# Layer-normalised latent cross-attention followed by a top-4 mixture-of-experts layer

A Trainium2 kernel in raw Bass, and a series of changes to it. Each change is traced through the code, then its result is given.

The kernel normalises `X`, builds the absorbed attention matrices `M` and `N` once, and then runs attention over `T` = 8 tiles of 128 rows. While tile `t` does its scores and softmax, the same pass finishes tile `t - 1`: output projection, residual, second norm, and routing to the top 4 of 16 experts. A last loop over `E` = 16 experts computes gate, up and down projections and adds the weighted results into `X`. The tensor engine writes eight PSUM banks, the scalar and vector engines evacuate them, gpsimd builds `BD` and the reciprocal square roots, and the sync engine issues the DMAs. Every hand-over between engines, and between dependent vector instructions, is a counted semaphore wait.

## The inputs

The reference program's inputs, by name, type and shape:

~~~text
x: float32 [16, 64, 256]
ctx_512: float32 [16, 64, 64]
L0_xattn_Wq: float32 [2048, 256]
L0_xattn_w_kc_q: float32 [16, 128, 192]
L0_xattn_w_kc_kv: float32 [16, 128, 64]
L0_xattn_W_qr: float32 [16, 192, 64]
L0_xattn_W_kr: float32 [16, 64, 64]
L0_xattn_Wo: float32 [256, 2048]
L0_ffn_router_w: float32 [16, 256]
L0_ffn_expert_bias: float32 [16]
L0_ffn_gate_proj: float32 [16, 256, 224]
L0_ffn_up_proj: float32 [16, 256, 224]
L0_ffn_down_proj: float32 [16, 224, 256]
~~~

## The kernel

This version passes the check below.

~~~python
from contextlib import ExitStack
import numpy as np
import concourse.bass as bass
from concourse import mybir
F32 = mybir.dt.float32
U32 = mybir.dt.uint32
ALU = mybir.AluOpType
ACT = mybir.ActivationFunctionType
AX = mybir.AxisListType
P = 128
B, S, D = 16, 64, 256
L, DC = 64, 64
H, K, CQ, R = 16, 128, 192, 64
E, F, TOPK = 16, 224, 4
T = B * S // P
IC = D // P
FH = F // 2
NP = H // 2
EPS = 1e-5
def build(nc, x, ctxd, rope_c, rope_s, wqrT, wkrT, kcqT_a, kcqT_b, wq, kckv, woT,
          rwT, bias, wgu, wd, ident, half, iota, out):
    with ExitStack() as es:
        def sb(name, shape, dt=F32):
            return es.enter_context(nc.sbuf_tensor(name, shape, dt))
        def sem(name):
            return es.enter_context(nc.semaphore(name))
        X = sb("X", [P, T, D])
        XN = sb("XN", [P, T, D])
        XNT = sb("XNT", [P, IC, T * P])
        KVD = sb("KVD", [P, B, DC])
        RC = sb("RC", [P, DC])
        RS = sb("RS", [P, DC])
        HALF = sb("HALF", [P, 2])
        KR = sb("KR", [P, B, DC])
        KT1 = sb("KT1", [P, B, DC])
        KVT = sb("KVT", [P, B, L])
        BD = sb("BD", [P, 2, P])
        WQR = sb("WQR", [R, H, CQ])
        WKR = sb("WKR", [R, H, DC])
        WORK = sb("WORK", [P, 2 * H * K])
        KCA = WORK[:, 0:H * K].rearrange("p (h k) -> p h k", h=H)
        KCB = WORK[0:CQ - P, H * K:].rearrange("p (h k) -> p h k", h=H)
        STAGE = sb("STAGE", [P, 2 * H * D])
        WQ = STAGE[:, 0:H * D].rearrange("p (h i) -> p h i", h=H)
        WO = STAGE[:, H * D:].rearrange("p (h i) -> p h i", h=H)
        WD = STAGE[0:FH, :].rearrange("p (e c i) -> p e c i", e=E, c=2)
        KCKV = sb("KCKV", [P, H, DC])
        CA = sb("CA", [P, H, DC])
        CB = sb("CB", [CQ - P, H, DC])
        EK = sb("EK", [P, H, DC])
        M = sb("M", [P, IC, H, DC])
        N = sb("N", [P, NP, D])
        GD = sb("GD", [P, NP, 2, P])
        PR = WORK[:, 0:1024].rearrange("p (b q l) -> p b q l", b=2, q=NP)
        PT = WORK[:, 1024:2048].rearrange("p (b n) -> p b n", b=2)
        CT = WORK[:, 2048:3072].rearrange("p (q n) -> p q n", q=NP)
        MX = sb("MX", [P, 2, NP])
        SM = sb("SM", [P, 2, NP])
        RI = sb("RI", [P, 2, NP])
        ST6 = sb("ST6", [P, T, 6])
        MV = sb("MV", [P, T, 2])
        VE = sb("VE", [P, T])
        RSTD = sb("RSTD", [P, T])
        ST62 = sb("ST62", [P, 6])
        MV2 = sb("MV2", [P, 2])
        VE2 = sb("VE2", [P, 1])
        RSTD2 = sb("RSTD2", [P, 1])
        MH = sb("MH", [P, 1])
        XN2 = sb("XN2", [P, D])
        XN2T = XN[:, :, :].rearrange("p t i -> p (t i)").rearrange("p (c n) -> p c n", c=IC)
        XN2C = sb("XN2C", [P, IC, P])
        RW = sb("RW", [P, IC, E])
        BI = sb("BI", [P, E])
        IDN = sb("IDN", [P, P])
        IOTA = sb("IOTA", [P, E])
        LG = sb("LG", [P, E])
        M8 = sb("M8", [P, 8])
        I8 = sb("I8", [P, 8], U32)
        I4F = sb("I4F", [P, TOPK])
        D4 = sb("D4", [P, TOPK])
        W4 = sb("W4", [P, TOPK])
        S4 = sb("S4", [P, 1])
        R4 = sb("R4", [P, 1])
        OH = sb("OH", [P, E, TOPK])
        OW = sb("OW", [P, E, TOPK])
        WT = sb("WT", [P, T, E])
        WGU = sb("WGU", [P, E, IC, 2 * F])
        SG = WORK[:, 3072:3072 + 2 * F].rearrange("p (b f) -> p b f", b=2)
        AC = WORK[:, 3584:3584 + 2 * F].rearrange("p (b f) -> p b f", b=2)
        ACT_T = CA[0:FH, :, :].rearrange("p h d -> p (h d)")[:, 0:4 * P].rearrange("p (b c n) -> p b c n", b=2, c=2)
        bank = [es.enter_context(nc.psum_tensor(f"bank{i}", [P, 512], F32)) for i in range(8)]
        ld = {n: sem(f"ld_{n}") for n in ("x", "kv", "const", "qr", "kc0", "kc1", "wq0", "wq1", "kckv", "wo0", "wo1",
                                          "router", "wgu", "wd")}
        absorb_done = sem("absorb_done")
        setup = sem("setup")
        ln_stats, ln_aggr, ln_eps, ln_rstd, ln_done = (sem(n) for n in ("ln_stats", "ln_aggr", "ln_eps", "ln_rstd", "ln_done"))
        ropa, ropb, ropc = sem("rope_cos"), sem("rope_sin"), sem("rope_done")
        xt_done, xt_evac = sem("xt_done"), sem("xt_evac")
        kvt_done, kvt_evac = sem("kvt_done"), sem("kvt_evac")
        c_done, c_evac = sem("c_done"), sem("c_evac")
        ek_done, ek_evac = sem("ek_done"), sem("ek_evac")
        m_done, m_evac = sem("m_done"), sem("m_evac")
        n_done, n_evac = sem("n_done"), sem("n_evac")
        g_done, g_evac_a, g_evac_v = sem("g_done"), sem("g_evac_act"), sem("g_evac_dve")
        s_done, max_done, sub_done, exp_done = sem("s_done"), sem("max_done"), sem("sub_done"), sem("exp_done")
        sum_done, rcp_done, norm_done = sem("sum_done"), sem("rcp_done"), sem("norm_done")
        pt_done, pt_evac = sem("pt_done"), sem("pt_evac")
        bd_ready = sem("bd_ready")
        ctx_done, ctx_evac = sem("ctx_done"), sem("ctx_evac")
        out_done, x1_done = sem("out_done"), sem("x1_done")
        l2_stats, l2_aggr, l2_eps, l2_rstd, l2_done = (sem(n) for n in ("l2_stats", "l2_aggr", "l2_eps", "l2_rstd", "l2_done"))
        xt2_done, xt2_evac, xt2_kept = sem("xt2_done"), sem("xt2_evac"), sem("xt2_kept")
        lg_done, lg_read, rt = sem("lg_done"), sem("lg_read"), sem("router_step")
        top_exp, xtra, wt_done = sem("top_exp"), sem("weights_step"), sem("weights_done")
        gu_done, silu_done, act_done = sem("gu_done"), sem("silu_done"), sem("act_done")
        at_done, at_evac = sem("at_done"), sem("at_evac")
        y_done, y_added = sem("y_done"), sem("y_added")
        stored = sem("stored")
        block = es.enter_context(nc.Block())
        @block.sync
        def _(sp):
            sp.dma_start(X[:, :, :], x).then_inc(ld["x"], 16)
            sp.dma_start(KVD[:, :, :], ctxd).then_inc(ld["kv"], 16)
            for dst, src in ((RC, rope_c), (RS, rope_s), (IDN, ident), (HALF, half)):
                sp.dma_start(dst[:, :], src).then_inc(ld["const"], 16)
            sp.dma_start(WQR[:, :, :], wqrT).then_inc(ld["qr"], 16)
            sp.dma_start(WKR[:, :, :], wkrT).then_inc(ld["qr"], 16)
            for g in range(2):
                h = slice(8 * g, 8 * g + 8)
                sp.dma_start(KCA[:, h, :], kcqT_a[:, h, :]).then_inc(ld[f"kc{g}"], 16)
                sp.dma_start(KCB[:, h, :], kcqT_b[:, h, :]).then_inc(ld[f"kc{g}"], 16)
            for g in range(2):
                sp.dma_start(WQ[:, 8 * g:8 * g + 8, :], wq[:, 8 * g:8 * g + 8, :]).then_inc(ld[f"wq{g}"], 16)
            sp.dma_start(KCKV[:, :, :], kckv).then_inc(ld["kckv"], 16)
            for g in range(2):
                sp.dma_start(WO[:, 8 * g:8 * g + 8, :], woT[:, 8 * g:8 * g + 8, :]).then_inc(ld[f"wo{g}"], 16)
            for dst, src in ((RW, rwT),):
                sp.dma_start(dst[:, :, :], src).then_inc(ld["router"], 16)
            for dst, src in ((BI, bias), (IOTA, iota)):
                sp.dma_start(dst[:, :], src).then_inc(ld["router"], 16)
            sp.dma_start(WGU[:, :, :, :], wgu).then_inc(ld["wgu"], 16)
            sp.wait_ge(m_done, 4)
            sp.wait_ge(n_done, 4)
            sp.dma_start(WD, wd).then_inc(ld["wd"], 16)
            sp.wait_ge(y_added, E * T)
            sp.dma_start(out, X[:, :, :]).then_inc(stored, 16)
            sp.wait_ge(stored, 16)
        @block.gpsimd
        def _(gp):
            gp.memset(MH[:, :], -0.5).then_inc(setup, 1)
            gp.memset(GD[:, :, :, :], 0.0).then_inc(setup, 1)
            gp.wait_ge(ld["kv"], 16)
            gp.wait_ge(ld["const"], 64)
            hd = DC // 2
            for lo in (0, hd):
                src = hd - lo
                gp.tensor_tensor(KT1[:, :, lo:lo + hd], KVD[:, :, src:src + hd],
                                 RS[:, lo:lo + hd].unsqueeze(1).to_broadcast([P, B, hd]), ALU.mult).then_inc(ropa, 1)
            gp.tensor_tensor(KR[:, :, :], KVD[:, :, :], RC[:, :].unsqueeze(1).to_broadcast([P, B, DC]),
                             ALU.mult).then_inc(ropa, 1)
            gp.wait_ge(ropa, 3)
            gp.tensor_tensor(KR[:, :, :], KR[:, :, :], KT1[:, :, :], ALU.add).then_inc(ropc, 1)
            gp.wait_ge(setup, 2)
            gp.wait_ge(ln_eps, 1)
            gp.tensor_tensor(RSTD[:, :], VE[:, :], MH[:, :].to_broadcast([P, T]), ALU.pow).then_inc(ln_rstd, 1)
            gp.wait_ge(ropc, 1)
            def tile(t, first=False):
                if not first:
                    gp.wait_ge(ctx_done, 2 * t)
                gp.tensor_tensor(BD[:, :, :].rearrange("p b (c d) -> p b c d", c=2),
                                 KR[:, bass.ds(2 * t, 2), :].unsqueeze(2).to_broadcast([P, 2, 2, DC]),
                                 HALF[:, :].unsqueeze(1).unsqueeze(3).to_broadcast([P, 2, 2, DC]),
                                 ALU.mult).then_inc(bd_ready, 1)
            def keep(t):
                gp.wait_ge(xt2_evac, t + 1)
                gp.tensor_copy(XN2T[:, :, bass.ts(t, P)], XN2C[:, :, :]).then_inc(xt2_kept, 1)
            def rstd2(t):
                gp.wait_ge(l2_eps, t + 1)
                gp.tensor_tensor(RSTD2[:, :], VE2[:, :], MH[:, :], ALU.pow).then_inc(l2_rstd, 1)
            tile(0, first=True)
            with gp.Fori(1, T) as t:
                tile(t)
                rstd2(t - 1)
                keep(t - 1)
            rstd2(T - 1)
            keep(T - 1)
        @block.scalar
        def _(act):
            def evac(dst, src):
                return act.activation(dst, src, ACT.Copy)
            for q in range(4):
                act.wait_ge(xt_done, q + 1)
                evac(XNT[:, :, 2 * q * P:(2 * q + 2) * P],
                     bank[q][:, :].rearrange("p (c n) -> p c n", c=IC)).then_inc(xt_evac, 1)
            for q in range(2):
                act.wait_ge(kvt_done, q + 1)
                evac(KVT[:, 8 * q:8 * q + 8, :],
                     bank[4 + q][:, :].rearrange("p (b l) -> p b l", b=8)).then_inc(kvt_evac, 1)
            for g in range(2):
                h = slice(8 * g, 8 * g + 8)
                act.wait_ge(c_done, g + 1)
                evac(CA[:, h, :], bank[g][:, :].rearrange("p (h d) -> p h d", h=8)).then_inc(c_evac, 1)
                evac(CB[:, h, :], bank[2 + g][0:CQ - P, :].rearrange("p (h d) -> p h d", h=8)).then_inc(c_evac, 1)
            for g in range(2):
                act.wait_ge(ek_done, g + 1)
                evac(EK[:, 8 * g:8 * g + 8, :],
                     bank[4 + g][:, :].rearrange("p (h d) -> p h d", h=8)).then_inc(ek_evac, 1)
            for g in range(4):
                act.wait_ge(m_done, g + 1)
                evac(M[:, :, 4 * g:4 * g + 4, :],
                     bank[6 + g % 2][:, :].rearrange("p (c h d) -> p c h d", c=IC, h=4)).then_inc(m_evac, 1)
            for j in range(4):
                act.wait_ge(n_done, j + 1)
                evac(N[:, 2 * j:2 * j + 2, :], bank[j][:, :].rearrange("p (h o) -> p h o", h=2)).then_inc(n_evac, 1)
            act.wait_ge(setup, 2)
            def g_half(t, g, first=False):
                act.wait_ge(g_done, 2 * t + g + 1)
                if not first:
                    act.wait_ge(s_done, 2 * t)
                evac(GD[0:64, 4 * g:4 * g + 4, :, 0:64],
                     bank[g][0:64, :].rearrange("p (q b s) -> p q b s", q=4, b=2)).then_inc(g_evac_a, 1)
            def exp(t, b):
                act.wait_ge(sub_done, 2 * t + b + 1)
                act.activation(PR[:, b, :, :], PR[:, b, :, :], ACT.Exp).then_inc(exp_done, 1)
            def pt(t, b, first=False):
                act.wait_ge(pt_done, 2 * t + b + 1)
                if not first:
                    act.wait_ge(ctx_done, 2 * t + b - 1)
                evac(PT[:, b, :], bank[2 + b][:, :]).then_inc(pt_evac, 1)
            def xt2(t, first=False):
                act.wait_ge(xt2_done, t + 1)
                if not first:
                    act.wait_ge(xt2_kept, t)
                    act.wait_ge(lg_done, t)
                evac(XN2C[:, :, :], bank[6][:, 0:IC * P].rearrange("p (c n) -> p c n", c=IC)).then_inc(xt2_evac, 1)
            def top(t):
                act.wait_ge(rt, 6 * t + 2)
                act.activation(D4[:, :], D4[:, :], ACT.Exp, accum_out=S4[:, :]).then_inc(top_exp, 1)
            def tile(t, first=False, last=False):
                exp(t, 0)
                exp(t, 1)
                pt(t, 0, first)
                if not last:
                    g_half(t + 1, 0)
                pt(t, 1, first)
                if not last:
                    g_half(t + 1, 1)
                if not first:
                    xt2(t - 1)
                    top(t - 1)
            g_half(0, 0, True)
            g_half(0, 1, True)
            tile(0, first=True)
            with act.Fori(1, T - 1) as t:
                tile(t)
            tile(T - 1, last=True)
            xt2(T - 1)
            top(T - 1)
            def expert(e, first=False):
                for t in range(T + 1):
                    if t < T:
                        act.wait_ge(gu_done, T * e + t + 1)
                        if not first or t >= 2:
                            act.wait_ge(act_done, T * e + t - 1)
                        act.activation(SG[:, t % 2, :], bank[t % 2][:, 0:F], ACT.Silu).then_inc(silu_done, 1)
                    if t > 0:
                        u = t - 1
                        act.wait_ge(at_done, T * e + u + 1)
                        if not first or u >= 2:
                            act.wait_ge(y_done, T * e + u - 1)
                        evac(ACT_T[:, u % 2, :, :],
                             bank[2 + u % 2][0:FH, 0:2 * P].rearrange("p (c n) -> p c n", c=2)).then_inc(at_evac, 1)
            expert(0, True)
            with act.Fori(1, E) as e:
                expert(e)
        @block.vector
        def _(dve):
            dve.wait_ge(ld["x"], 16)
            for t in range(T):
                dve.bn_stats(ST6[:, t, :], X[:, t, :]).then_inc(ln_stats, 1)
            for t in range(T):
                dve.wait_ge(ln_stats, t + 1)
                dve.bn_aggr(MV[:, t, :], ST6[:, t, :]).then_inc(ln_aggr, 1)
            dve.wait_ge(ln_aggr, T)
            dve.tensor_scalar(VE[:, :], MV[:, :, 1], EPS, None, ALU.add).then_inc(ln_eps, 1)
            dve.wait_ge(ln_rstd, 1)
            for t in range(T):
                dve.tensor_scalar(XN[:, t, :], X[:, t, :], MV[:, t, 0:1], RSTD[:, t:t + 1],
                                  ALU.subtract, ALU.mult).then_inc(ln_done, 1)
            dve.wait_ge(setup, 2)
            def g_half(t, g, first=False):
                dve.wait_ge(g_done, 2 * t + g + 1)
                if not first:
                    dve.wait_ge(s_done, 2 * t)
                dve.tensor_copy(GD[64:128, 4 * g:4 * g + 4, :, 64:128],
                                bank[g][64:128, :].rearrange("p (q b s) -> p q b s", q=4, b=2)).then_inc(g_evac_v, 1)
            def scores(t, b, first=False):
                u = 2 * t + b
                sc = bank[2 + b][:, :].rearrange("p (q l) -> p q l", q=NP)
                dve.wait_ge(s_done, u + 1)
                dve.tensor_reduce(MX[:, b, :], sc, AX.X, ALU.max).then_inc(max_done, 1)
                dve.wait_ge(max_done, u + 1)
                if not first:
                    dve.wait_ge(pt_done, u - 1)
                dve.tensor_tensor(PR[:, b, :, :], sc, MX[:, b, :].unsqueeze(2).to_broadcast([P, NP, L]),
                                  ALU.subtract).then_inc(sub_done, 1)
            def norm(t, b):
                u = 2 * t + b
                dve.wait_ge(exp_done, u + 1)
                dve.tensor_reduce(SM[:, b, :], PR[:, b, :, :], AX.X, ALU.add).then_inc(sum_done, 1)
                dve.wait_ge(sum_done, u + 1)
                dve.reciprocal(RI[:, b, :], SM[:, b, :]).then_inc(rcp_done, 1)
                dve.wait_ge(rcp_done, u + 1)
                dve.tensor_tensor(PR[:, b, :, :], PR[:, b, :, :], RI[:, b, :].unsqueeze(2).to_broadcast([P, NP, L]),
                                  ALU.mult).then_inc(norm_done, 1)
            def latent(t, b, first=False):
                dve.wait_ge(ctx_done, 2 * t + b + 1)
                if not first:
                    dve.wait_ge(out_done, t)
                dve.tensor_copy(CT[:, :, 64 * b:64 * b + 64],
                                bank[4][:, :].rearrange("p (q s) -> p q s", q=NP)).then_inc(ctx_evac, 1)
            def wait_alone(s, n):
                dve.wait_ge(setup, 2)
                dve.wait_ge(s, n)
            def residual(t):
                dve.wait_ge(out_done, t + 1)
                xt = X[:, bass.ds(t, 1), :].rearrange("p a i -> p (a i)")
                dve.tensor_tensor(xt, bank[5][:, 0:D], xt, ALU.add).then_inc(x1_done, 1)
                wait_alone(x1_done, t + 1)
                dve.bn_stats(ST62[:, :], xt).then_inc(l2_stats, 1)
                wait_alone(l2_stats, t + 1)
                dve.bn_aggr(MV2[:, :], ST62[:, :]).then_inc(l2_aggr, 1)
                dve.wait_ge(l2_aggr, t + 1)
                dve.tensor_scalar(VE2[:, :], MV2[:, 1:2], EPS, None, ALU.add).then_inc(l2_eps, 1)
            def norm2(t, first=False):
                dve.wait_ge(l2_rstd, t + 1)
                if not first:
                    dve.wait_ge(xt2_done, t)
                xt = X[:, bass.ds(t, 1), :].rearrange("p a i -> p (a i)")
                dve.tensor_scalar(XN2[:, :], xt, MV2[:, 0:1], RSTD2[:, :], ALU.subtract, ALU.mult).then_inc(l2_done, 1)
            def router(t):
                r = 6 * t
                dve.wait_ge(lg_done, t + 1)
                dve.tensor_tensor(LG[:, :], bank[7][:, 0:E], BI[:, :], ALU.add).then_inc(lg_read, 1)
                wait_alone(lg_read, t + 1)
                dve.max(M8[:, :], LG[:, :]).then_inc(rt, 1)
                dve.wait_ge(rt, r + 1)
                dve.tensor_scalar(D4[:, :], M8[:, 0:TOPK], M8[:, 0:1], None, ALU.subtract).then_inc(rt, 1)
                dve.max_index(I8[:, :], M8[:, :], LG[:, :]).then_inc(rt, 1)
                dve.wait_ge(rt, r + 3)
                dve.tensor_copy(I4F[:, :], I8[:, 0:TOPK]).then_inc(rt, 1)
                dve.wait_ge(rt, r + 4)
                dve.tensor_tensor(OH[:, :, :], IOTA[:, :].unsqueeze(2).to_broadcast([P, E, TOPK]),
                                  I4F[:, :].unsqueeze(1).to_broadcast([P, E, TOPK]), ALU.is_equal).then_inc(rt, 1)
                dve.wait_ge(top_exp, t + 1)
                dve.reciprocal(R4[:, :], S4[:, :]).then_inc(rt, 1)
                dve.wait_ge(rt, r + 6)
                dve.tensor_scalar(W4[:, :], D4[:, :], R4[:, :], None, ALU.mult).then_inc(xtra, 1)
                dve.wait_ge(xtra, 2 * t + 1)
                dve.tensor_tensor(OW[:, :, :], OH[:, :, :], W4[:, :].unsqueeze(1).to_broadcast([P, E, TOPK]),
                                  ALU.mult).then_inc(xtra, 1)
                dve.wait_ge(xtra, 2 * t + 2)
                dve.tensor_reduce(WT[:, bass.ds(t, 1), :].rearrange("p a e -> p (a e)"), OW[:, :, :], AX.X,
                                  ALU.add).then_inc(wt_done, 1)
                dve.wait_ge(wt_done, t + 1)
            def tile(t, first=False, last=False):
                scores(t, 0, first)
                scores(t, 1, first)
                if not first:
                    residual(t - 1)
                norm(t, 0)
                norm(t, 1)
                if not first:
                    norm2(t - 1)
                if not last:
                    g_half(t + 1, 0)
                latent(t, 0, first)
                if not last:
                    g_half(t + 1, 1)
                if not first:
                    router(t - 1)
                latent(t, 1, first)
            dve.wait_ge(ld["router"], 48)
            g_half(0, 0, True)
            g_half(0, 1, True)
            tile(0, first=True)
            with dve.Fori(1, T - 1) as t:
                tile(t)
            tile(T - 1, last=True)
            residual(T - 1)
            norm2(T - 1)
            router(T - 1)
            def expert(e, first=False):
                for t in range(T + 2):
                    if t < T:
                        dve.wait_ge(silu_done, T * e + t + 1)
                        if not first or t >= 2:
                            dve.wait_ge(at_done, T * e + t - 1)
                        dve.tensor_tensor(AC[:, t % 2, :], SG[:, t % 2, :], bank[t % 2][:, F:2 * F], ALU.mult).then_inc(act_done, 1)
                    if t > 1:
                        u = t - 2
                        dve.wait_ge(y_done, T * e + u + 1)
                        if not first:
                            dve.wait_ge(y_added, T * (e - 1) + u + 1)
                        dve.scalar_tensor_tensor(X[:, u, :], bank[4 + u % 2][:, 0:D],
                                                 WT[:, u, bass.ds(e, 1)] if not first else WT[:, u, 0:1],
                                                 X[:, u, :], ALU.mult, ALU.add).then_inc(y_added, 1)
            expert(0, True)
            with dve.Fori(1, E) as e:
                expert(e)
        @block.tensor
        def _(pe):
            pe.wait_ge(ld["const"], 64)
            for t in range(T):
                pe.wait_ge(ln_done, t + 1)
                for c in range(IC):
                    last = pe.transpose(bank[t // 2][:, c * 2 * P + (t % 2) * P:c * 2 * P + (t % 2 + 1) * P],
                                        XN[:, t, c * P:(c + 1) * P], IDN[:, :])
                if t % 2:
                    last.then_inc(xt_done, 1)
            pe.wait_ge(ld["qr"], 32)
            for g in range(2):
                pe.wait_ge(xt_evac, 4)
                for h in range(8 * g, 8 * g + 8):
                    o = slice((h % 8) * DC, (h % 8 + 1) * DC)
                    pe.matmul(bank[g][:, o], WQR[:, h, 0:P], WKR[:, h, :], start=True, stop=True)
                    last = pe.matmul(bank[2 + g][0:CQ - P, o], WQR[:, h, P:CQ], WKR[:, h, :], start=True, stop=True)
                last.then_inc(c_done, 1)
            pe.wait_ge(ropc, 1)
            for b in range(B):
                last = pe.matmul(bank[4 + b // 8][0:64, (b % 8) * L:(b % 8 + 1) * L], KR[0:64, b, :], IDN[0:64, 0:64],
                                 start=True, stop=True)
                last = pe.matmul(bank[4 + b // 8][64:128, (b % 8) * L:(b % 8 + 1) * L], KR[64:128, b, :],
                                 IDN[64:128, 64:128], start=True, stop=True)
                if b % 8 == 7:
                    last.then_inc(kvt_done, 1)
            for g in range(2):
                pe.wait_ge(ld[f"kc{g}"], 32)
                pe.wait_ge(c_evac, 2 * g + 2)
                pe.wait_ge(kvt_evac, g + 1)
                for h in range(8 * g, 8 * g + 8):
                    o = bank[4 + g][:, (h % 8) * DC:(h % 8 + 1) * DC]
                    pe.matmul(o, KCA[:, h, :], CA[:, h, :], start=True, stop=False)
                    last = pe.matmul(o, KCB[:, h, :], CB[:, h, :], start=False, stop=True)
                last.then_inc(ek_done, 1)
            for g in range(4):
                pe.wait_ge(ld[f"wq{g // 2}"], 16)
                pe.wait_ge(ek_evac, g // 2 + 1)
                if g >= 2:
                    pe.wait_ge(m_evac, g - 1)
                for h in range(4 * g, 4 * g + 4):
                    for c in range(IC):
                        o = (c * 4 + h % 4) * DC
                        last = pe.matmul(bank[6 + g % 2][:, o:o + DC], WQ[:, h, c * P:(c + 1) * P], EK[:, h, :],
                                         start=True, stop=True)
                last.then_inc(m_done, 1)
            pe.wait_ge(ld["kckv"], 16)
            for j in range(4):
                pe.wait_ge(ld[f"wo{j // 2}"], 16)
                pe.wait_ge(c_evac, 4)
                for p2 in range(2):
                    for h2 in range(2):
                        h = 4 * j + 2 * p2 + h2
                        last = pe.matmul(bank[j][64 * p2:64 * p2 + 64, h2 * D:(h2 + 1) * D], KCKV[:, h, :], WO[:, h, :],
                                         start=True, stop=True)
                last.then_inc(n_done, 1)
            def queries(t, g, first=False):
                if not first:
                    pe.wait_ge(g_evac_a, 2 * t + g - 1)
                    pe.wait_ge(g_evac_v, 2 * t + g - 1)
                for q in range(4):
                    for c in range(IC):
                        h = 8 * g + 2 * q
                        last = pe.matmul(bank[g][:, q * P:(q + 1) * P],
                                         M[:, c, h:h + 2, :].rearrange("p h d -> p (h d)"),
                                         XNT[:, c, bass.ts(t, P)], start=(c == 0), stop=(c == IC - 1))
                last.then_inc(g_done, 1)
            def scores(t, b, first=False):
                pe.wait_ge(g_evac_a, 2 * t + 2)
                pe.wait_ge(g_evac_v, 2 * t + 2)
                if not first:
                    pe.wait_ge(pt_evac, 2 * t + b - 1)
                for q in range(NP):
                    last = pe.matmul(bank[2 + b][:, q * L:(q + 1) * L], GD[:, q, b, :],
                                     KVT[:, bass.ds(2 * t + b, 1), :].rearrange("p a l -> p (a l)"),
                                     start=True, stop=True)
                last.then_inc(s_done, 1)
            def transposed(t, b):
                pe.wait_ge(norm_done, 2 * t + b + 1)
                for j in range(4):
                    last = pe.transpose(bank[2 + b][:, j * P:(j + 1) * P],
                                        PR[:, b, 2 * j:2 * j + 2, :].rearrange("p q l -> p (q l)"), IDN[:, :])
                last.then_inc(pt_done, 1)
            def attend(t, b, first=False):
                pe.wait_ge(pt_evac, 2 * t + b + 1)
                pe.wait_ge(bd_ready, t + 1)
                if not first or b:
                    pe.wait_ge(ctx_evac, 2 * t + b)
                pe.matmul(bank[4][:, :], BD[:, b, :], PT[:, b, :], start=True, stop=True).then_inc(ctx_done, 1)
            def project(t, first=False):
                pe.wait_ge(ctx_evac, 2 * t + 2)
                if not first:
                    pe.wait_ge(x1_done, t)
                for q in range(NP):
                    last = pe.matmul(bank[5][:, 0:D], CT[:, q, :], N[:, q, :], start=(q == 0), stop=(q == NP - 1))
                last.then_inc(out_done, 1)
            def route(t, first=False):
                pe.wait_ge(l2_done, t + 1)
                if not first:
                    pe.wait_ge(xt2_evac, t)
                for c in range(IC):
                    last = pe.transpose(bank[6][:, c * P:(c + 1) * P], XN2[:, c * P:(c + 1) * P], IDN[:, :])
                last.then_inc(xt2_done, 1)
            def logits(t, first=False):
                pe.wait_ge(xt2_evac, t + 1)
                if not first:
                    pe.wait_ge(lg_read, t)
                for c in range(IC):
                    last = pe.matmul(bank[7][:, 0:E], XN2C[:, c, :], RW[:, c, :],
                                     start=(c == 0), stop=(c == IC - 1))
                last.then_inc(lg_done, 1)
            def tile(t, first=False, last=False):
                scores(t, 0, first)
                scores(t, 1, first)
                if not first:
                    project(t - 1, False)
                transposed(t, 0)
                if not last:
                    queries(t + 1, 0)
                attend(t, 0, first)
                transposed(t, 1)
                if not first:
                    route(t - 1, False)
                if not last:
                    queries(t + 1, 1)
                if not first:
                    logits(t - 1, False)
                attend(t, 1, first)
            pe.wait_ge(m_evac, 4)
            pe.wait_ge(n_evac, 4)
            pe.wait_ge(ld["router"], 48)
            queries(0, 0, True)
            queries(0, 1, True)
            tile(0, first=True)
            with pe.Fori(1, T - 1) as t:
                tile(t)
            tile(T - 1, last=True)
            project(T - 1)
            route(T - 1)
            logits(T - 1)
            pe.wait_ge(ld["wgu"], 16)
            pe.wait_ge(ld["wd"], 16)
            pe.wait_ge(xt2_kept, T)
            def expert(e, first=False):
                for t in range(T + 2):
                    if t < T:
                        if not first or t >= 2:
                            pe.wait_ge(act_done, T * e + t - 1)
                        for c in range(IC):
                            w = WGU[:, 0, c, :] if first else WGU[:, bass.ds(e, 1), c, :].rearrange("p a f -> p (a f)")
                            last = pe.matmul(bank[t % 2][:, 0:2 * F], XN2T[:, c, t * P:(t + 1) * P], w,
                                             start=(c == 0), stop=(c == IC - 1))
                        last.then_inc(gu_done, 1)
                    if 1 <= t <= T:
                        u = t - 1
                        pe.wait_ge(act_done, T * e + u + 1)
                        if not first or u >= 2:
                            pe.wait_ge(at_evac, T * e + u - 1)
                        for c in range(2):
                            last = pe.transpose(bank[2 + u % 2][0:FH, c * P:(c + 1) * P],
                                                AC[:, u % 2, c * FH:(c + 1) * FH], IDN[:, :])
                        last.then_inc(at_done, 1)
                    if t > 1:
                        u = t - 2
                        pe.wait_ge(at_evac, T * e + u + 1)
                        if not first or u >= 2:
                            pe.wait_ge(y_added, T * e + u - 1)
                        for c in range(2):
                            w = WD[:, 0, c, :] if first else WD[:, bass.ds(e, 1), c, :].rearrange("p a f -> p (a f)")
                            last = pe.matmul(bank[4 + u % 2][:, 0:D], ACT_T[:, u % 2, c, :], w,
                                             start=(c == 0), stop=(c == 1))
                        last.then_inc(y_done, 1)
            expert(0, True)
            with pe.Fori(1, E) as e:
                expert(e)
_OUT = ((B, S, D), "float32")
def kernel(**inputs):
    import concourse.bacc as bacc
    from concourse.bass_utils import run_bass_kernel_spmd
    a = {k: np.asarray(v) for k, v in inputs.items()}
    def w(name):
        return a["L0_xattn_" + name]
    def f(name):
        return a["L0_ffn_" + name]
    inv = (np.float32(1.0) / np.float32(10000.0) ** (np.arange(0, DC, 2, dtype=np.float32) / np.float32(DC))).astype(np.float32)
    ang = np.arange(L, dtype=np.float32)[:, None] * inv[None, :]
    cos = np.repeat(np.cos(ang), 2, axis=-1).astype(np.float32)
    sin = np.repeat(np.sin(ang), 2, axis=-1).astype(np.float32)
    sin[:, :DC // 2] *= -1.0
    kvd = a["ctx_512"].transpose(1, 0, 2)
    arrays = {
        "x": a["x"].reshape(T, P, D).transpose(1, 0, 2),
        "ctxd": np.concatenate([kvd, kvd], axis=0),
        "rope_c": np.concatenate([cos, cos], axis=0),
        "rope_s": np.concatenate([sin, sin], axis=0),
        "wqrT": w("W_qr").transpose(2, 0, 1),
        "wkrT": w("W_kr").transpose(2, 0, 1),
        "kcqT_a": w("w_kc_q").transpose(2, 0, 1)[:P],
        "kcqT_b": w("w_kc_q").transpose(2, 0, 1)[P:],
        "wq": w("Wq").reshape(H, K, D).transpose(1, 0, 2),
        "kckv": w("w_kc_kv").transpose(1, 0, 2),
        "woT": w("Wo").reshape(D, H, K).transpose(2, 1, 0),
        "rwT": f("router_w").reshape(E, IC, P).transpose(2, 1, 0),
        "bias": np.concatenate([f("expert_bias").reshape(1, E)] * P, axis=0),
        "wgu": np.concatenate([f("gate_proj"), f("up_proj")], axis=2).reshape(E, IC, P, 2 * F).transpose(2, 0, 1, 3),
        "wd": f("down_proj").reshape(E, 2, FH, D).transpose(2, 0, 1, 3),
        "ident": np.eye(P, dtype=np.float32),
        "half": np.repeat(np.eye(2, dtype=np.float32), P // 2, axis=0),
        "iota": np.concatenate([np.arange(E, dtype=np.float32).reshape(1, E)] * P, axis=0),
    }
    arrays = {k: np.ascontiguousarray(v) for k, v in arrays.items()}
    nc = bacc.Bacc("TRN2", target_bir_lowering=False, num_devices=1)
    args = [nc.dram_tensor(k, v.shape, mybir.dt.from_np(v.dtype), kind="ExternalInput").ap() for k, v in arrays.items()]
    res = nc.dram_tensor("out", (P, T, D), F32, kind="ExternalOutput").ap()
    build(nc, *args, res)
    r = run_bass_kernel_spmd(nc, [arrays], core_ids=[0])
    return r.results[0]["out"].transpose(1, 0, 2).reshape(B, S, D)
~~~

## The check

Each version is built for the chip and then run in the instruction-level simulator with its race detector on. The run must end, and the outputs must be finite and agree with the reference within bounds. A version can fail by a data race (a PSUM bank conflict among them), a semaphore race, a deadlock, NaN or inf, wrong values, a read of memory that it has not written, or a refusal by the build. The simulator fills memory that was never written with NaN and refuses most reads of bytes that still belong to an earlier tile.

## Change 1, to the kernel above

~~~diff
--- before.py
+++ after.py
@@ -236,7 +236,7 @@
             def top(t):
                 act.wait_ge(rt, 6 * t + 2)
                 act.activation(D4[:, :], D4[:, :], ACT.Exp, accum_out=S4[:, :]).then_inc(top_exp, 1)
-            def tile(t, first=False, last=False):
+            def tile(t, first=False, second=False, last=False):
                 exp(t, 0)
                 exp(t, 1)
                 pt(t, 0, first)
@@ -246,12 +246,13 @@
                 if not last:
                     g_half(t + 1, 1)
                 if not first:
-                    xt2(t - 1)
+                    xt2(t - 1, second)
                     top(t - 1)
             g_half(0, 0, True)
             g_half(0, 1, True)
             tile(0, first=True)
-            with act.Fori(1, T - 1) as t:
+            tile(1, second=True)
+            with act.Fori(2, T - 1) as t:
                 tile(t)
             tile(T - 1, last=True)
             xt2(T - 1)
@@ -363,7 +364,7 @@
                 dve.tensor_reduce(WT[:, bass.ds(t, 1), :].rearrange("p a e -> p (a e)"), OW[:, :, :], AX.X,
                                   ALU.add).then_inc(wt_done, 1)
                 dve.wait_ge(wt_done, t + 1)
-            def tile(t, first=False, last=False):
+            def tile(t, first=False, second=False, last=False):
                 scores(t, 0, first)
                 scores(t, 1, first)
                 if not first:
@@ -371,7 +372,7 @@
                 norm(t, 0)
                 norm(t, 1)
                 if not first:
-                    norm2(t - 1)
+                    norm2(t - 1, second)
                 if not last:
                     g_half(t + 1, 0)
                 latent(t, 0, first)
@@ -384,7 +385,8 @@
             g_half(0, 0, True)
             g_half(0, 1, True)
             tile(0, first=True)
-            with dve.Fori(1, T - 1) as t:
+            tile(1, second=True)
+            with dve.Fori(2, T - 1) as t:
                 tile(t)
             tile(T - 1, last=True)
             residual(T - 1)
@@ -519,11 +521,11 @@
                     last = pe.matmul(bank[7][:, 0:E], XN2C[:, c, :], RW[:, c, :],
                                      start=(c == 0), stop=(c == IC - 1))
                 last.then_inc(lg_done, 1)
-            def tile(t, first=False, last=False):
+            def tile(t, first=False, second=False, last=False):
                 scores(t, 0, first)
                 scores(t, 1, first)
                 if not first:
-                    project(t - 1, False)
+                    project(t - 1, second)
                 transposed(t, 0)
                 if not last:
                     queries(t + 1, 0)
@@ -534,7 +536,7 @@
                 if not last:
                     queries(t + 1, 1)
                 if not first:
-                    logits(t - 1, False)
+                    logits(t - 1, second)
                 attend(t, 1, first)
             pe.wait_ge(m_evac, 4)
             pe.wait_ge(n_evac, 4)
@@ -542,7 +544,8 @@
             queries(0, 0, True)
             queries(0, 1, True)
             tile(0, first=True)
-            with pe.Fori(1, T - 1) as t:
+            tile(1, second=True)
+            with pe.Fori(2, T - 1) as t:
                 tile(t)
             tile(T - 1, last=True)
             project(T - 1)
~~~

The change takes `tile(1)` out of the loops of the scalar, vector and tensor engines and passes `second` to `xt2`, `norm2`, `project` and `logits`. Two things are to be checked: whether each wait that `second` removes asks only for a count of zero, and whether the loops from 2, with the peeled tile, still match the tiles that gpsimd's `Fori(1, T)` serves.

In tile 1 the four helpers receive `t - 1` = 0. With `second` true, `xt2` omits its waits on `xt2_kept` and `lg_done`, `norm2` its wait on `xt2_done`, `project` its wait on `x1_done`, and `logits` its wait on `lg_read`. Each of these asks for a count of `t`, here 0, which any semaphore already holds. They guard `XN2C`, `XN2`, `bank[5]` and `bank[7]` against readers of an earlier tile, and index 0 has none. The set-up users of the two banks are covered by `ek_evac` at 2 and `m_evac` at 4, and the unconditional waits stay.

With `T` = 8, each of the three streams runs `tile(0)`, `tile(1)`, the loop over 2 to 6, and `tile(7)`: eight tiles, none twice. The gpsimd pass for 1 waits for `ctx_done` 2, `l2_eps` 1 and `xt2_evac` 1. These come from tile 0's two `attend` calls, `residual(0)` and `xt2(0)`. It returns `bd_ready` 2, `l2_rstd` 1 and `xt2_kept` 1, the counts that `attend(1, b)`, `norm2(0)` and `xt2(1)` await. Both places hold.

Verdict: it passes the check.

Result: the version passed the check.

## Change 2, to the kernel above

~~~diff
--- before.py
+++ after.py
@@ -344,9 +344,9 @@
                 dve.tensor_tensor(LG[:, :], bank[7][:, 0:E], BI[:, :], ALU.add).then_inc(lg_read, 1)
                 wait_alone(lg_read, t + 1)
                 dve.max(M8[:, :], LG[:, :]).then_inc(rt, 1)
-                dve.wait_ge(rt, r + 1)
+                wait_alone(rt, r + 1)
+                dve.max_index(I8[:, :], M8[:, :], LG[:, :]).then_inc(rt, 1)
                 dve.tensor_scalar(D4[:, :], M8[:, 0:TOPK], M8[:, 0:1], None, ALU.subtract).then_inc(rt, 1)
-                dve.max_index(I8[:, :], M8[:, :], LG[:, :]).then_inc(rt, 1)
                 dve.wait_ge(rt, r + 3)
                 dve.tensor_copy(I4F[:, :], I8[:, 0:TOPK]).then_inc(rt, 1)
                 dve.wait_ge(rt, r + 4)
@@ -410,7 +410,7 @@
                 expert(e)
         @block.tensor
         def _(pe):
-            pe.wait_ge(ld["const"], 64)
+            pe.wait_ge(ld["const"], 48)
             for t in range(T):
                 pe.wait_ge(ln_done, t + 1)
                 for c in range(IC):
~~~

The change issues `max_index` before the `tensor_scalar` that writes `D4`, behind `wait_alone`, and lowers the tensor engine's first wait on `ld["const"]` to 48. Two things are to be checked: whether `rt` at `6 * t + 2` in `top` implies that `D4` has been written, and whether `IDN` has landed before the first `pe.transpose` reads it.

In the changed `router`, `rt` rises first for `max`, then for `max_index`, then for the `tensor_scalar` that writes `D4`. `top` waits for `6 * t + 2`, which the first two supply alone. `Exp` may therefore read and overwrite `D4` before the vector engine has written it. That is a data race, but `router(0)` follows all of tile 0's attention, whereas the other place is the tensor engine's opening wait.

Four DMAs add 16 each to `ld["const"]`: `RC`, `RS`, `IDN`, `HALF`. The wait now asks for 48 of 64. The Trainium skill, page "DMA: Bandwidth & Descriptors", states that completion is not FIFO per issuing engine. So `RC`, `RS`, `HALF` reach 48 as well as `RC`, `RS`, `IDN` do, and the count does not say which. That ambiguity is a semaphore race.

On a chip `IDN` would still be in place: the first `pe.transpose` also waits for `ln_done`, which follows `ln_rstd`, issued behind `gp.wait_ge(ld["const"], 64)`. This wait breaks the simulator's rule but would do no harm on a chip; the read of `D4` could do harm.

Verdict: it fails with a semaphore race.

Result: the version failed with a semaphore race.

~~~text
SemaphoreRace: PE (I-855) waits for semaphore $102 ld_const >= 48, which can be met by SP (I-54) (incremented it to 16), SP (I-55) (incremented it to 32), SP (I-56) (incremented it to 48) and also by SP (I-55) (incremented it to 32), SP (I-56) (incremented it to 48), SP (I-57) (incremented it to 64): on hardware the wait may pass after either.
~~~

## Change 3, to the kernel above

~~~diff
--- before.py
+++ after.py
@@ -320,8 +320,8 @@
                 dve.tensor_copy(CT[:, :, 64 * b:64 * b + 64],
                                 bank[4][:, :].rearrange("p (q s) -> p q s", q=NP)).then_inc(ctx_evac, 1)
             def wait_alone(s, n):
-                dve.wait_ge(setup, 2)
                 dve.wait_ge(s, n)
+                dve.wait_ge(setup, 3)
             def residual(t):
                 dve.wait_ge(out_done, t + 1)
                 xt = X[:, bass.ds(t, 1), :].rearrange("p a i -> p (a i)")
@@ -344,9 +344,9 @@
                 dve.tensor_tensor(LG[:, :], bank[7][:, 0:E], BI[:, :], ALU.add).then_inc(lg_read, 1)
                 wait_alone(lg_read, t + 1)
                 dve.max(M8[:, :], LG[:, :]).then_inc(rt, 1)
-                dve.wait_ge(rt, r + 1)
+                wait_alone(rt, r + 1)
+                dve.max_index(I8[:, :], M8[:, :], LG[:, :]).then_inc(rt, 1)
                 dve.tensor_scalar(D4[:, :], M8[:, 0:TOPK], M8[:, 0:1], None, ALU.subtract).then_inc(rt, 1)
-                dve.max_index(I8[:, :], M8[:, :], LG[:, :]).then_inc(rt, 1)
                 dve.wait_ge(rt, r + 3)
                 dve.tensor_copy(I4F[:, :], I8[:, 0:TOPK]).then_inc(rt, 1)
                 dve.wait_ge(rt, r + 4)
~~~

The change has `wait_alone` wait on `s` and then for 3 on `setup`, and in `router` issues `max_index`, behind `wait_alone`, before the `tensor_scalar` that writes `D4`. Two things are to be checked: whether `setup` receives the three increments that `wait_alone` awaits, and whether `rt` at `6 * t + 2` in `top` implies that `D4` has been written.

The increments of `setup` are two: one from `gp.memset(MH[:, :], -0.5)` and one from the memset of `GD`, both outside any loop. `wait_alone` now ends in `dve.wait_ge(setup, 3)`. Its first call is in `residual(0)`, in the vector engine's tile 1, after both `scores(1, b)`. There `x1_done` is 1, so the first wait passes, and the second stays one short for good.

`norm(1, 0)` follows in the vector stream, so `norm_done` stays at 2 while `transposed(1, 0)` asks for 3. `pt_done` therefore stays at 2 and the scalar engine's `pt(1, 0)` asks for 3. gpsimd waits in `rstd2(0)` for `l2_eps`, which `residual(0)` would give further on. The sync engine waits for `y_added` at 128. All four depend on the held vector engine.

In `router`, `rt` at `6 * t + 2` now counts `max` and `max_index`, with the write of `D4` third, so `top` could run `Exp` on `D4` too early. This second fault is not met: `router(0)` stands after `residual(0)` in tile 1, and `top(0)` after `pt(1, 0)`.

Verdict: it deadlocks.

Result: the version deadlocked.

~~~text
DeadlockException: Deadlock detected!
simulate(): machine quiescent with 15 timeline(s) still parked — deadlock:
  The program has branches, so an instruction said to be still to come may never run.
  Core 0: DVE is stuck at I-488 (BNStats, kernel.py:330): setup (Sem115) is 2 and must be >= 3. Everything found on this core that adds to it has run; PL I-82 (Memset, kernel.py:151) is the last in program order.
  Core 0: ACT is stuck at I-204 (RegisterAlu, just before kernel.py:190): pt_done (Sem146) is 2 and must be >= 3. PE I-1195 (Matmult, kernel.py:491) would add 1, but comes 3 instructions after I-1192, where PE is stuck; 3 more instructions would add to it.
  Core 0: SP is stuck at I-77 (DMACopy, kernel.py:146): y_added (Sem173) is 0 and must be >= 128. DVE I-681 (TensorScalarPtr, kernel.py:405) would add 1, but comes 104 instructions af
~~~
